# A change to a kernel

A Trainium2 kernel in raw Bass. Each change is traced through the code before it is run; then its result is given, and at the end why.

## The inputs

From the reference program:

~~~python
kernel_name = 'mk_audio_tower_d1_tok_audfeat768_r4_c40f69'
~~~

The reference program's inputs, by name, type and shape:

~~~text
x: float32 [64, 256, 192]
L0_tok_Wq: float32 [8, 16]
L0_tok_bq: float32 [8]
L0_tok_Wkv: float32 [16, 16]
L0_tok_bkv: float32 [8]
L0_attn_Wq: float32 [192, 768]
L0_attn_Wk: float32 [192, 192]
L0_attn_Wv: float32 [192, 192]
L0_attn_Wo: float32 [768, 192]
L0_ffn_in_weight: float32 [768, 192]
L0_ffn_in_bias: float32 [768]
L0_ffn_out_weight: float32 [768, 192]
~~~

## The kernel

This version passes the check below. Parts that the changes do not touch are left out, as marked.

~~~python
from contextlib import ExitStack
import numpy as np
import concourse.bass as bass
from concourse import mybir
ALU = mybir.AluOpType
ACT = mybir.ActivationFunctionType
F32 = mybir.dt.float32
F32R = mybir.dt.float32r
BF16 = mybir.dt.bfloat16
AX_X = mybir.AxisListType.X
P = 128
D = 192
D2 = D - P
DP = 2 * P
T = 16
T2 = T // 2
NH, NKV, HD = 12, 3, 64
REP = NH // NKV
DQ, DKV = NH * HD, NKV * HD
BANKW = 384
HALF = HD // 2
HID = 768
NM = HID // P
# ... lines 24 to 27 left out
SLOT = {h: h if h < 8 else (8, 9, 10, 11)[h - 8] for h in range(NH)}
# ... lines 29 to 47 left out
def program(nc, x, w_tok, b_tok, bq_row, w_att1, w_att2, wo, w_in1, w_in2, b_in, w_out,
            c_ident, c_rope_c, c_rope_s, c_rope_qc, c_rope_qs, c_mask, c_blk, out):
    NSEQ = x.shape[0]
    NP = NSEQ // 2
    with ExitStack() as ctx:
        def sb(name, shape, dt=F32):
            return ctx.enter_context(nc.sbuf_tensor(name, shape, dt))
        def sem(name):
            return ctx.enter_context(nc.semaphore(name))
        RING = [ctx.enter_context(nc.psum_tensor(f"ring{a}", [P, 1536], F32)) for a in range(2)]
        B6 = ctx.enter_context(nc.psum_tensor("bank6", [P, 512], F32))
        B7 = ctx.enter_context(nc.psum_tensor("bank7", [P, 512], F32))
# ... lines 60 to 66 stand in the diff
        bias_sc = sb("bias_sc", [P, 1])
        w_raw1, w_raw2 = sb("w_raw1", [P, 1152]), sb("w_raw2", [P, 1152])
        WH1, WL1, W2S = (sb(n, [P, 1152], F32R) for n in ("WH1", "WL1", "W2S"))
        wo_sb = sb("wo_sb", [P, NM, D])
        win_raw = sb("win_raw", [P, 2 * HID])
        FH1, FL1, F2S = (sb(n, [P, HID], F32R) for n in ("FH1", "FL1", "F2S"))
        b_hid, wout_sb = sb("b_hid", [P, NM]), sb("wout_sb", [P, NM, D])
# ... lines 74 to 76 left out
        t_q = sb("t_q", [P, 2, D])
        t_s, t_e, t_a, t_aT = (sb(n, [P, 2, P]) for n in ("t_s", "t_e", "t_a", "t_aT"))
        t_neg, t_sum, t_rs = (sb(n, [P, 2]) for n in ("t_neg", "t_sum", "t_rs"))
        t_v, h_next, h_cur = (sb(n, [P, 2, D]) for n in ("t_v", "h_next", "h_cur"))
        st1, mv1, ve1, rs1 = sb("st1", [P, 2, 6]), sb("mv1", [P, 2, 2]), sb("ve1", [P, 2]), sb("rs1", [P, 2])
        xn = sb("xn", [P, 2, DP])
        XH, XL = sb("XH", [P, 2, DP], F32R), sb("XL", [P, 2, DP], F32R)
        rot_c, rot_s = sb("rot_c", [P, 2, DQ + DKV]), sb("rot_s", [P, 2, DQ + DKV])
        q_tok, k_tok = sb("q_tok", [P, 2, DQ]), sb("k_tok", [P, 2, DP])
        qkT = sb("qkT", [P, 2, DQ + DP])
# ... lines 87 to 93 stand in the diff
        G, out_sb = sb("G", [P, NM, 2 * P]), sb("out_sb", [P, 2, D])
# ... lines 95 to 100 stand in the diff
        tqk_out, s_masked, s_max = (sem(n) for n in ("tqk_out", "s_masked", "s_max"))
        t_exp, t_rcp, t_norm = sem("t_exp"), sem("t_rcp"), sem("t_norm")
        aT_out, vq_out, h_out = sem("aT_out"), sem("vq_out"), sem("h_out")
        ln1_st, ln1_mv, ln1_ve, ln1_rs, xn_out = (
            sem(n) for n in ("ln1_st", "ln1_mv", "ln1_ve", "ln1_rs", "xn_out"))
        h_kept = sem("h_kept")
        xT_mm, XH_out, XL_out = sem("xT_mm"), sem("XH_out"), sem("XL_out")
        qkv_mm = sem("qkv_mm")
        rot_out = sem("rot_out")
        v_out, q_out = sem("v_out"), sem("q_out")
# ... lines 111 to 119 stand in the diff
        hid_mm = sem("hid_mm")
        gelu_out = sem("gelu_out")
        ffn_mm, res_out, stored = sem("ffn_mm"), sem("res_out"), sem("stored")
        x_dram = x.rearrange("s (i r) d -> s r i d", i=2)
        block = ctx.enter_context(nc.Block())
        def need(eng, s, value):
            if not isinstance(value, int) or value > 0:
                eng.wait_ge(s, value)
        def wait_apart(eng, passed, *waits):
            for s, v in waits:
                need(eng, s, v)
            eng.sem_inc(passed, 1)
# ... lines 132 to 140 left out
        def _(sp):
            for dst, src in ((wrep[:].rearrange("p j s -> p (j s)"), w_tok), (blk[:], c_blk), (bias_rows[:], b_tok),
                             (bqk_row[:, 0:P], bq_row)):
                sp.dma_start(dst, src).then_inc(s_w1, 16)
            def step(p, att, tok, ffn):
                if tok:
                    n = p + 1
                    need(sp, h_mm, n)
                    for a in range(2):
                        rows = x_dram[bass.ds(2 * n + a, 1)].rearrange("o r i d -> (o r) i d")
                        sp.dma_start(x_sb[:, :, a, :], rows).then_inc(x_loaded, 16)
                        sp.dma_start(x2_sb[:, :, a * D2:(a + 1) * D2], rows[:, :, P:D]).then_inc(x_loaded, 16)
                if ffn:
                    n = p - 1
                    sp.wait_ge(res_out, n + 1)
                    for k in range(2):
                        sp.dma_start(out[bass.ds(2 * n, 2), k * D2:(k + 1) * D2].rearrange("a r d -> r a d"),
                                     out_sb[(1 - k) * D2:(2 - k) * D2]).then_inc(stored, 16)
            step(-1, False, True, False)
            for dst, src in ((smask, c_mask), (ident, c_ident), (rope_c, c_rope_c), (rope_s, c_rope_s),
                             (rope_qc, c_rope_qc), (rope_qs, c_rope_qs)):
                sp.dma_start(dst[:], src).then_inc(s_const, 16)
# ... lines 163 to 168 left out
            sp.wait_ge(stored, 32 * NP)
        @block.scalar
        def _(act):
            act.wait_ge(x_loaded, 64)
            for dst, src in ((w_raw1, w_att1), (w_raw2, w_att2)):
                act.dma_start(dst[:], src).then_inc(s_w2, 16)
            for dst, src in ((win_raw[:, 0:HID], w_in1), (win_raw[:, HID:2 * HID], w_in2), (b_hid[:], b_in),
                             (wo_sb[:], wo.rearrange("(m r) d -> r m d", r=P)),
                             (wout_sb[:], w_out.rearrange("(m r) d -> r m d", r=P))):
                act.dma_start(dst, src).then_inc(s_w3, 16)
            act.wait_ge(s_w2, 16 * 2)
            nc.scalar.copy(WH1[:], w_raw1[:]).then_inc(s_hi, 1)
# ... lines 181 to 248 stand in the diff
                    if isinstance(p, int) and p == -1:
# ... lines 250 to 261 stand in the diff
                    wait_apart(pool, pool_passed, (ln2_mv, done))
                    nc.gpsimd.tensor_scalar(ve2[:, a:a + 1], mv2[:, a, 1:2], EPS, None, ALU.add).then_inc(ln2_ve, 1)
# ... lines 264 to 302 stand in the diff
                    pool.wait_ge(ln1_ve, n + 1)
# ... lines 304 to 309 stand in the diff
            dve.wait_ge(s_w1, 16 * 4)
            nc.vector.tensor_scalar(wrep[:, 0, :], wrep[:, 0, :], TOK_SCALE, None, ALU.mult).then_inc(s_scaled, 1)
            nc.vector.tensor_scalar(bias_sc[:], bias_rows[:, 0:1], TOK_SCALE, None, ALU.mult).then_inc(s_scaled, 1)
            nc.vector.tensor_scalar(bqk_row[:, 0:P], bqk_row[:, 0:P], TOK_SCALE, None, ALU.mult).then_inc(s_scaled, 1)
            nc.vector.memset(bqk_row[:, P:DP], 0.0).then_inc(s_scaled, 1)
            dve.wait_ge(s_scaled, 4)
            blk_v = blk[:].rearrange("p (b s) -> p b s", s=T2)
            for j, dst in ((0, bd_qk[:, 0:P // 2]), (1, bd_qk[:, P // 2:P]),
                           (2, bd_vqv[:, 0]), (0, bd_vqv[:, 1]), (2, bd_vqv[:, 2])):
                nc.vector.tensor_tensor(dst.rearrange("p (b s) -> p b s", s=T2), blk_v,
                                        wrep[:, j:j + 1, :].broadcast_to([P, 8, T2]), ALU.mult).then_inc(s_bd, 1)
            def attention_lo():
                dve.wait_ge(s_hi, 2)
                nc.vector.tensor_tensor(WL1[:], w_raw1[:], WH1[:].bitcast(F32), ALU.subtract).then_inc(s_lo, 1)
                nc.vector.tensor_tensor(W2S[D2:P, :], w_raw2[D2:P, :], W2S[D2:P, :].bitcast(F32),
                                        ALU.subtract).then_inc(s_lo, 1)
            def ffn_lo():
                dve.wait_ge(s_hi, 4)
                nc.vector.tensor_tensor(FL1[:], win_raw[:, 0:HID], FH1[:].bitcast(F32), ALU.subtract).then_inc(s_lo, 1)
                nc.vector.tensor_tensor(F2S[D2:P, :], win_raw[D2:P, HID:2 * HID], F2S[D2:P, :].bitcast(F32),
                                        ALU.subtract).then_inc(s_lo, 1)
            def stats(src, st, mv, a, s_st, s_mv, done):
                nc.vector.bn_stats(st[:, a, :], src[:, a, :]).then_inc(s_st, 1)
                wait_apart(dve, dve_passed, (s_st, done))
                nc.vector.bn_aggr(mv[:, a, :], st[:, a, :]).then_inc(s_mv, 1)
            def normalise(src, mean_var, rs, dst, a):
                nc.vector.tensor_scalar(dst[:, a, 0:D], src[:, a, :], mean_var[:, a, 0:1], rs[:, a:a + 1],
                                        ALU.subtract, ALU.mult)
                return nc.vector.tensor_scalar(dst[:, a, D:DP], src[:, a, P:D], mean_var[:, a, 0:1], rs[:, a:a + 1],
                                               ALU.subtract, ALU.mult)
            def step(p, att, tok, ffn):
                n = p + 1
                def rotate(a, banks):
                    if banks[0] == 0:
                        need(dve, q_out, 8 * (p - 1) + 4 * a + 4)
                    for b in banks:
                        heads = 6 if b < 2 else NKV
                        src = RING[a][:, 512 * b:512 * b + heads * HD]
                        c = slice(b * BANKW, b * BANKW + heads * HD)
                        dve.wait_ge(qkv_mm, 6 * p + 3 * a + b + 1)
                        cos_t, sin_t = (rope_qc, rope_qs) if b < 2 else (rope_c, rope_s)
                        cos = cos_t[:].rearrange("p (o d) -> p o d", o=1).broadcast_to([P, heads, HD])
                        sin = sin_t[:].rearrange("p (o t d) -> p o t d", o=1, t=2).broadcast_to([P, heads, 2, HALF])
                        nc.vector.tensor_tensor(rot_c[:, a, c].rearrange("p (h d) -> p h d", d=HD),
                                                src.rearrange("p (h d) -> p h d", d=HD), cos, ALU.mult)
                        nc.vector.tensor_tensor(rot_s[:, a, c].rearrange("p (h t d) -> p h t d", t=2, d=HALF),
                                                src.rearrange("p (h t d) -> p h t d", t=2, d=HALF)[:, :, ::-1, :],
                                                sin, ALU.mult).then_inc(rot_out, 1)
                def v_out_of_psum(a):
                    need(dve, pv_mm, 4 * (p - 1) + 2 * a + 2)
                    nc.vector.tensor_copy(v_tok[:, a], RING[a][:, 1024 + DKV:1024 + 2 * DKV]).then_inc(v_out, 1)
                def key_max(a):
                    for g in range(NKV):
                        dve.wait_ge(sc_mm, 6 * p + 3 * a + (2, 1, 3)[g])
                        nc.vector.tensor_reduce(
# ... lines 365 to 400 stand in the diff
                        dve.wait_ge(s_bd, 5)
# ... lines 402 to 411 stand in the diff
                    dve.wait_ge(s_mm, n + 1)
                    for a, bank in enumerate((B6, B7)):
                        nc.vector.tensor_tensor(t_s[:, a, :], bank[:, 2 * D:2 * D + P], smask[:],
                                                ALU.add).then_inc(s_masked, 1)
# ... lines 416 to 422 stand in the diff
                    dve.wait_ge(t_exp, 2 * n + 2)
                    nc.vector.reciprocal(t_rs[:], t_sum[:]).then_inc(t_rcp, 1)
                    dve.wait_ge(t_rcp, n + 1)
                    for a in range(2):
                        nc.vector.tensor_scalar(t_a[:, a, :], t_e[:, a, :], t_rs[:, a:a + 1], None,
# ... lines 428 to 433 stand in the diff
                    nc.vector.tensor_tensor(h_next[:], B6[:, 0:2 * D].rearrange("p (a d) -> p a d", a=2), t_q[:],
                                            ALU.add).then_inc(h_out, 1)
                    dve.wait_ge(h_out, n + 1)
                    for a in range(2):
                        nc.vector.bn_stats(st1[:, a, :], h_next[:, a, :]).then_inc(ln1_st, 1)
# ... lines 439 to 457 stand in the diff
                                            XH[:].rearrange("p a c -> p (a c)").bitcast(F32),
                                            ALU.subtract).then_inc(XL_out, 1)
                if att:
# ... lines 461 to 467 stand in the diff
            def group(out_ap, terms):
                for i, (lhsT, rhs) in enumerate(terms):
                    last = nc.tensor.matmul(out_ap, lhsT, rhs, start=(i == 0), stop=(i == len(terms) - 1))
                return last
# ... lines 472 to 478 stand in the diff
                    for b in banks:
                        c = slice(b * BANKW, (b + 1) * BANKW)
                        group(RING[a][:, 512 * b:512 * b + BANKW],
                              ((x1h, WH1[:, c]), (x1h, WL1[:, c]), (x1l, WH1[:, c]),
                               (x2h, W2S[:, c]), (x2l, W2S[:, c]))).then_inc(qkv_mm, 1)
                def qk_turned(a):
                    for t in range(8):
                        if t in (0, 3, 6):
                            pe.wait_ge(q_out, 8 * p + 4 * a + (1, 2, 4)[t // 3])
                        src = q_tok[:, a, t * P:(t + 1) * P] if t < 6 else k_tok[:, a, (t - 6) * P:(t - 5) * P]
                        last = nc.tensor.transpose(RING[a][:, t * P:(t + 1) * P], src, ident[:])
# ... lines 490 to 495 stand in the diff
                        last = nc.tensor.matmul(B6[:, a * D:(a + 1) * D], G[:, m, a * P:(a + 1) * P], wout_sb[:, m, :],
                                                start=(m == 0), stop=(m == NM - 1))
                    last.then_inc(ffn_mm, 1)
                def scores(a):
                    pe.wait_ge(qT_out, 4 * p + 2 * a + 2)
                    pe.wait_ge(v_out, 2 * p + a + 1)
                    for h in SCORE_ORDER:
                        t, half = divmod(HEADS.index(h), 2)
                        if h == 10:
                            pe.wait_ge(low_mm, 2 * p + a + 1)
                        rows, s, k0 = slice(half * HD, (half + 1) * HD), SLOT[h], DQ + (P if h >= 8 else 0)
                        last = nc.tensor.matmul(RING[a][:, s * P:(s + 1) * P], qkT[rows, a, t * P:(t + 1) * P],
                                                qkT[rows, a, k0:k0 + P], start=True, stop=True)
                        if h in BANK_ENDS:
# ... lines 510 to 523 stand in the diff
                            last = nc.tensor.matmul(RING[a][k * HD:(k + 1) * HD, 512 * b:512 * b + n_cols],
                                                    v_tok[:, a, g * HD:(g + 1) * HD], src, start=True, stop=True)
                        last.then_inc(pv_mm, 1)
                def ffn_first():
# ... lines 528 to 534 stand in the diff
                            c = slice(m * P, (m + 1) * P)
                            h1h, h2h = (HH[:, k].rearrange("p a t -> p (a t)") for k in range(2))
                            h1l, h2l = (HL[:, k].rearrange("p a t -> p (a t)") for k in range(2))
                            for i, (w, h) in enumerate(((FH1, h1h), (FL1, h1h), (F2S, h2h), (FH1, h1l), (F2S, h2l))):
                                if m == 0 and i == 3:
                                    pe.wait_ge(HL_out, p)
                                last = nc.tensor.matmul(bank[:, (m % 2) * DP:(m % 2 + 1) * DP], w[:, c], h,
                                                        start=(i == 0), stop=(i == 4))
                        last.then_inc(hid_mm, 1)
                qk_columns = (slice(1, 3), slice(0, 4, 3))
                def tok_qk_rest():
                    pe.wait_ge(x_loaded, 64 * (n + 1))
                    if isinstance(p, int) and p >= 0:
                        need(pe, XL_out, n)
                    for i in range(2):
# ... lines 550 to 556 stand in the diff
                            last = nc.tensor.matmul(dst, x_sb[:, i, a, 0:P], bd_qk[:], start=True, stop=True)
                    last.then_inc(qkT_mm, 1)
                def tok_v_scores():
                    pe.wait_ge(tqk_out, n + 1)
                    for i, bank in enumerate((B6, B7)):
                        nc.tensor.matmul(bank[:, 0:2 * D], bd_vqv[:, i:i + 2].rearrange("p b c -> p (b c)"),
                                         x_sb[:, i].rearrange("p a d -> p (a d)"), start=True, stop=True)
                    for a, bank in enumerate((B6, B7)):
                        own = slice(a * D2, (a + 1) * D2)
                        last = group(bank[:, 2 * D:2 * D + P], (
                            (qkT1[:, a, 0:P], qkT1[:, a, P:DP]), (qkT2[own, 0:P], qkT2[own, P:DP])))
# ... lines 568 to 573 stand in the diff
                        pe.wait_ge(t_norm, 2 * n + a + 1)
                        last = nc.tensor.transpose(B7[:, a * P:(a + 1) * P], t_a[:, a, :], ident[:])
                    last.then_inc(aT_mm, 1)
                def tok_h():
                    pe.wait_ge(aT_out, n + 1)
                    for a in range(2):
                        last = nc.tensor.matmul(B6[:, a * D:(a + 1) * D], t_aT[:, a, :], t_v[:, a, :],
                                                start=True, stop=True)
                    last.then_inc(h_mm, 1)
                def x_turned():
                    for a in range(2):
                        pe.wait_ge(xn_out, 2 * n + a + 1)
                        nc.tensor.transpose(B7[:, a * DP:a * DP + P], xn[:, a, 0:P], ident[:])
                        last = nc.tensor.transpose(B7[:, a * DP + P:(a + 1) * DP], xn[:, a, P:DP], ident[:])
# ... lines 588 to 605 stand in the diff
                if first == "tok":
                    pe.wait_ge(s_bd, 5)
                if first == "att":
                    pe.wait_ge(s_lo, 2)
                if first == "ffn":
                    pe.wait_ge(s_lo, 4)
                if att:
# ... lines 613 to 660 stand in the diff
    w_att = np.concatenate([Wq[:, order], Wk, Wv], axis=1)
    w_in = in_weight.T
    return {
# ... lines 664 to 691 left out
~~~

## The check

Each version is built for the chip and then run in the instruction-level simulator with its race detector on. The run must end, and the outputs must be finite and agree with the reference within bounds. A version can fail by a data race, a semaphore race, a deadlock, NaN or inf, wrong values, a read of memory that it has not written, or a refusal by the build. The simulator fills memory that was never written with NaN and refuses most reads of bytes that still belong to an earlier tile.

## Change 1, to the kernel above

~~~diff
--- before.py
+++ after.py
@@ -60,7 +60,7 @@
         ident, rope_c, rope_s = sb("ident", [P, P]), sb("rope_c", [P, HD]), sb("rope_s", [P, HD])
         rope_qc, rope_qs = sb("rope_qc", [P, HD]), sb("rope_qs", [P, HD])
         smask, blk = sb("smask", [P, P]), sb("blk", [P, P // 2])
-        half_neg, neg_one, warm = sb("half_neg", [P, 2]), sb("neg_one", [P, REP]), sb("warm", [P, 1])
+        half_neg, warm = sb("half_neg", [P, 2]), sb("warm", [P, 2])
         wrep = sb("wrep", [P, 3, T2])
         bd_qk, bd_vqv = sb("bd_qk", [P, P]), sb("bd_vqv", [P, 3, P // 2])
         bqk_row, bias_rows = sb("bqk_row", [P, DP]), sb("bias_rows", [P, 2])
@@ -87,7 +87,7 @@
         m_neg, e_sum, e_rcp = (sb(n, [P, 2, NH]) for n in ("m_neg", "e_sum", "e_rcp"))
         E, ET = sb("E", [P, 2, NH * P]), sb("ET", [P, 2, NH * P])
         v_tok, OT = sb("v_tok", [P, 2, DKV]), sb("OT", [P, 2, DQ])
-        h2 = sb("h2", [P, 2, D])
+        h2, h2_kept = sb("h2", [P, 2, D]), sb("h2_kept", [P, 2, D])
         st2, mv2, ve2, rs2 = sb("st2", [P, 2, 6]), sb("mv2", [P, 2, 2]), sb("ve2", [P, 2]), sb("rs2", [P, 2])
         hn = sb("hn", [P, 2, DP])
         HH, HL = sb("HH", [P, 2, 2, P], F32R), sb("HL", [P, 2, 2, P], F32R)
@@ -95,6 +95,7 @@
         s_const, s_w1, s_w2, s_w3 = sem("s_const"), sem("s_w1"), sem("s_w2"), sem("s_w3")
         s_scaled, s_bd, s_hi, s_lo, s_zero, s_warm = (
             sem(n) for n in ("s_scaled", "s_bd", "s_hi", "s_lo", "s_zero", "s_warm"))
+        s_warm_exp = sem("s_warm_exp")
         pool_passed, dve_passed = sem("pool_passed"), sem("dve_passed")
         x_loaded = sem("x_loaded")
         qkT_mm, s_mm, aT_mm, h_mm = (sem(n) for n in ("qkT_mm", "s_mm", "aT_mm", "h_mm"))
@@ -111,9 +112,9 @@
         qT_mm, qT_out = sem("qT_mm"), sem("qT_out")
         sc_mm, low_mm, max_out, exp_out = sem("sc_mm"), sem("low_mm"), sem("max_out"), sem("exp_out")
         rcp_out, prob_out = sem("rcp_out"), sem("prob_out")
-        ET_mm, ET_out = sem("ET_mm"), sem("ET_out")
+        ET_mm, ET_act, ET_dve = sem("ET_mm"), sem("ET_act"), sem("ET_dve")
         pv_mm, OT_out = sem("pv_mm"), sem("OT_out")
-        y_mm, h2_out = sem("y_mm"), sem("h2_out")
+        y_mm, h2_out, h2_copied = sem("y_mm"), sem("h2_out"), sem("h2_copied")
         ln2_st, ln2_mv, ln2_ve, ln2_rs, hn_out = (
             sem(n) for n in ("ln2_st", "ln2_mv", "ln2_ve", "ln2_rs", "hn_out"))
         hT_mm, HH_out, HL_out = sem("hT_mm"), sem("HH_out"), sem("HL_out")
@@ -181,68 +182,71 @@
             nc.scalar.copy(W2S[:], w_raw2[:]).then_inc(s_hi, 1)
             def step(p, att, tok, ffn):
                 n = p + 1
-                if ffn:
-                    act.wait_ge(hT_mm, p)
-                    nc.scalar.copy(HH[:].rearrange("p c a t -> p (c a t)"), B6[:]).then_inc(HH_out, 1)
                 def qk_turned(a):
                     for b in range(2):
                         c = slice(512 * b, 512 * (b + 1))
                         act.wait_ge(qT_mm, 4 * p + 2 * a + b + 1)
                         nc.scalar.copy(qkT[:, a, c], RING[a][:, c]).then_inc(qT_out, 1)
-                if ffn:
-                    act.wait_ge(s_warm, p)
-                    nc.scalar.activation(warm[:], warm[:], ACT.Gelu).then_inc(s_warm, 1)
-                if att:
-                    qk_turned(0)
-                if ffn:
-                    for m in range(NM):
-                        act.wait_ge(hid_mm, 3 * (p - 1) + m // 2 + 1)
-                        bank = (B7, B6, B7)[m // 2]
-                        nc.scalar.activation(G[:, m, :], bank[:, (m % 2) * DP:(m % 2 + 1) * DP], ACT.Gelu,
-                                             bias=b_hid[:, m:m + 1]).then_inc(gelu_out, 1)
-                if att:
-                    qk_turned(1)
                 def score_exp(a, g):
                     act.wait_ge(max_out, 6 * p + 3 * a + g + 1)
                     for s in range(REP * g, REP * (g + 1)):
                         last = nc.scalar.activation(E[:, a, s * P:(s + 1) * P], RING[a][:, s * P:(s + 1) * P], ACT.Exp,
                                                     bias=m_neg[:, a, s:s + 1], accum_out=e_sum[:, a, s:s + 1])
                     last.then_inc(exp_out, 1)
+                def late_probs_turned(g):
+                    act.wait_ge(ET_mm, 6 * p - 3 + g + 1)
+                    nc.scalar.copy(ET[:, 1, 512 * g:512 * (g + 1)],
+                                   RING[1][:, 512 * g:512 * (g + 1)]).then_inc(ET_act, 1)
+                def heads_out(a, q):
+                    for b, c in enumerate((slice(0, 512), slice(512, DQ))):
+                        act.wait_ge(pv_mm, 4 * q + 2 * a + b + 1)
+                        nc.scalar.copy(OT[:, a, c], RING[a][:, c]).then_inc(OT_out, 1)
+                def tok_vq(i, bank):
+                    act.wait_ge(s_masked, 2 * n + i + 1)
+                    for k, (dst, bias) in enumerate(((t_v, bias_rows[:, 1:2]), (t_q, bias_sc[:]))):
+                        r0 = (i ^ k) * (P // 2)
+                        rows = slice(r0, r0 + P // 2)
+                        nc.scalar.activation(dst[rows], bank[rows, 0:2 * D].rearrange("p (a d) -> p a d", a=2),
+                                             ACT.Identity, bias=bias[rows]).then_inc(vq_out, 1)
+                if ffn:
+                    late_probs_turned(0)
+                    late_probs_turned(2)
+                if att:
+                    qk_turned(0)
+                if ffn:
+                    heads_out(1, p - 1)
                 if att:
                     for g in range(NKV):
                         score_exp(0, g)
-                    score_exp(1, 0)
-                    score_exp(1, 1)
-                if tok:
+                if tok:
+                    if isinstance(p, int) and p == -1:
+                        act.wait_ge(s_scaled, 4)
+                    tok_vq(0, B6)
                     act.wait_ge(s_max, n + 1)
                     for a in range(2):
                         nc.scalar.activation(t_e[:, a, :], t_s[:, a, :], ACT.Exp, bias=t_neg[:, a:a + 1],
                                              accum_out=t_sum[:, a:a + 1]).then_inc(t_exp, 1)
-                    if isinstance(p, int) and p == -1:
-                        act.wait_ge(s_scaled, 4)
-                    for i, bank in enumerate((B6, B7)):
-                        act.wait_ge(s_masked, 2 * n + i + 1)
-                        for k, (dst, bias) in enumerate(((t_v, bias_rows[:, 1:2]), (t_q, bias_sc[:]))):
-                            r0 = (i ^ k) * (P // 2)
-                            rows = slice(r0, r0 + P // 2)
-                            nc.scalar.activation(dst[rows], bank[rows, 0:2 * D].rearrange("p (a d) -> p a d", a=2),
-                                                 ACT.Identity, bias=bias[rows]).then_inc(vq_out, 1)
-                if att:
-                    score_exp(1, 2)
+                    tok_vq(1, B7)
+                if ffn:
+                    act.wait_ge(hT_mm, p)
+                    nc.scalar.copy(HH[:].rearrange("p c a t -> p (c a t)"), B6[:]).then_inc(HH_out, 1)
+                    act.wait_ge(s_warm, p)
+                    nc.scalar.activation(warm[:, 0:1], warm[:, 0:1], ACT.Gelu).then_inc(s_warm, 1)
+                    for m in range(NM):
+                        act.wait_ge(hid_mm, 3 * (p - 1) + m // 2 + 1)
+                        bank = (B7, B6, B7)[m // 2]
+                        nc.scalar.activation(G[:, m, :], bank[:, (m % 2) * DP:(m % 2 + 1) * DP], ACT.Gelu,
+                                             bias=b_hid[:, m:m + 1]).then_inc(gelu_out, 1)
+                if att:
+                    heads_out(0, p)
                 if tok:
                     act.wait_ge(aT_mm, n + 1)
                     nc.scalar.copy(t_aT[:].rearrange("p a c -> p (a c)"), B7[:, 0:DP]).then_inc(aT_out, 1)
-                def heads_out(a):
-                    for b, c in enumerate((slice(0, 512), slice(512, DQ))):
-                        act.wait_ge(pv_mm, 4 * p + 2 * a + b + 1)
-                        nc.scalar.copy(OT[:, a, c], RING[a][:, c]).then_inc(OT_out, 1)
-                if att:
-                    for g in range(NKV):
-                        act.wait_ge(ET_mm, 6 * p + 3 + g + 1)
-                        nc.scalar.copy(ET[:, 1, 512 * g:512 * (g + 1)],
-                                       RING[1][:, 512 * g:512 * (g + 1)]).then_inc(ET_out, 1)
-                    heads_out(0)
-                    heads_out(1)
+                if att:
+                    qk_turned(1)
+                    act.wait_ge(s_warm_exp, p + 1)
+                    nc.scalar.activation(warm[:, 1:2], warm[:, 1:2], ACT.Exp).then_inc(s_warm_exp, 1)
+                    score_exp(1, 0)
                 if tok:
                     act.wait_ge(xT_mm, n + 1)
                     nc.scalar.copy(XH[:].rearrange("p a c -> p (a c)"), B7[:]).then_inc(XH_out, 1)
@@ -250,12 +254,15 @@
                         act.wait_ge(s_w3, 16 * 5)
                         nc.scalar.copy(FH1[:], win_raw[:, 0:HID]).then_inc(s_hi, 1)
                         nc.scalar.copy(F2S[:], win_raw[:, HID:2 * HID]).then_inc(s_hi, 1)
+                if att:
+                    score_exp(1, 1)
+                    score_exp(1, 2)
             run(act, step)
         @block.gpsimd
         def _(pool):
             nc.gpsimd.memset(half_neg[:], -0.5).then_inc(s_zero, 1)
-            nc.gpsimd.memset(warm[:], 0.0).then_inc(s_warm, 1)
-            nc.gpsimd.memset(neg_one[:], -1.0).then_inc(s_zero, 1)
+            nc.gpsimd.memset(warm[:, 0:1], 0.0).then_inc(s_warm, 1)
+            nc.gpsimd.memset(warm[:, 1:2], 0.0).then_inc(s_warm_exp, 1)
             def step(p, att, tok, ffn):
                 n = p + 1
                 def rstd2(done, a):
@@ -264,39 +271,44 @@
                     pool.wait_ge(ln2_ve, done)
                     nc.gpsimd.tensor_tensor(rs2[:, a:a + 1], ve2[:, a:a + 1], half_neg[:, 0:1],
                                             ALU.pow).then_inc(ln2_rs, 1)
+                def turned_in(a):
+                    need(pool, qT_mm, 4 * (p - 1) + 2 * a + 2)
+                    for b in range(3):
+                        pool.wait_ge(rot_out, 6 * p + 3 * a + b + 1)
+                        if b < 2:
+                            c = slice(b * BANKW, (b + 1) * BANKW)
+                            nc.gpsimd.tensor_tensor(q_tok[:, a, c], rot_c[:, a, c], rot_s[:, a, c],
+                                                    ALU.add).then_inc(q_out, 1)
+                        else:
+                            c = slice(DQ, DQ + 2 * HD)
+                            nc.gpsimd.tensor_tensor(k_tok[:, a, 0:2 * HD], rot_c[:, a, c], rot_s[:, a, c],
+                                                    ALU.add).then_inc(q_out, 1)
+                            c = slice(DQ + 2 * HD, DQ + DKV)
+                            kc, ks = (r[:, a, c].rearrange("p (o d) -> p o d", o=1).broadcast_to([P, 2, HD])
+                                      for r in (rot_c, rot_s))
+                            nc.gpsimd.tensor_tensor(k_tok[:, a, 2 * HD:].rearrange("p (o d) -> p o d", o=2),
+                                                    kc, ks, ALU.add).then_inc(q_out, 1)
+                def probs(a, g, q):
+                    pool.wait_ge(rcp_out, 6 * q + 3 * a + g + 1)
+                    e = E[:, a, 512 * g:512 * (g + 1)].rearrange("p (h k) -> p h k", h=REP)
+                    r = e_rcp[:, a, REP * g:REP * (g + 1)].rearrange("p (h o) -> p h o", o=1).broadcast_to([P, REP, P])
+                    nc.gpsimd.tensor_tensor(e, e, r, ALU.mult).then_inc(prob_out, 1)
+                if ffn:
+                    probs(1, 2, p - 1)
+                if att:
+                    turned_in(0)
                 if ffn:
                     rstd2(2 * p, 1)
                 if att:
-                    for a in range(2):
-                        need(pool, qT_mm, 4 * (p - 1) + 2 * a + 2)
-                        for b in range(3):
-                            pool.wait_ge(rot_out, 6 * p + 3 * a + b + 1)
-                            if b < 2:
-                                c = slice(b * BANKW, (b + 1) * BANKW)
-                                nc.gpsimd.tensor_tensor(q_tok[:, a, c], rot_c[:, a, c], rot_s[:, a, c],
-                                                        ALU.add).then_inc(q_out, 1)
-                            else:
-                                c = slice(DQ, DQ + 2 * HD)
-                                nc.gpsimd.tensor_tensor(k_tok[:, a, 0:2 * HD], rot_c[:, a, c], rot_s[:, a, c],
-                                                        ALU.add).then_inc(q_out, 1)
-                                c = slice(DQ + 2 * HD, DQ + DKV)
-                                kc, ks = (r[:, a, c].rearrange("p (o d) -> p o d", o=1).broadcast_to([P, 2, HD])
-                                          for r in (rot_c, rot_s))
-                                nc.gpsimd.tensor_tensor(k_tok[:, a, 2 * HD:].rearrange("p (o d) -> p o d", o=2),
-                                                        kc, ks, ALU.add).then_inc(q_out, 1)
                     wait_apart(pool, pool_passed, (h2_out, 2 * p))
                     nc.gpsimd.tensor_copy(h_cur[:], h_next[:]).then_inc(h_kept, 1)
-                    for a in range(2):
-                        for g in range(NKV):
-                            done, own = 6 * p + 3 * a + g + 1, slice(REP * g, REP * (g + 1))
-                            pool.wait_ge(exp_out, done)
-                            nc.gpsimd.tensor_tensor(e_rcp[:, a, own], e_sum[:, a, own], neg_one[:],
-                                                    ALU.pow).then_inc(rcp_out, 1)
-                            pool.wait_ge(rcp_out, done)
-                            probs = E[:, a, 512 * g:512 * (g + 1)].rearrange("p (h k) -> p h k", h=REP)
-                            nc.gpsimd.tensor_tensor(
-                                probs, probs, e_rcp[:, a, own].rearrange("p (h o) -> p h o", o=1)
-                                .broadcast_to([P, REP, P]), ALU.mult).then_inc(prob_out, 1)
+                if ffn:
+                    wait_apart(pool, pool_passed, (h2_out, 2 * p), (res_out, p - 1))
+                    nc.gpsimd.tensor_copy(h2_kept[:], h2[:]).then_inc(h2_copied, 1)
+                if att:
+                    for g in range(NKV):
+                        probs(0, g, p)
+                    turned_in(1)
                 if tok:
                     wait_apart(pool, pool_passed, (ln1_mv, 2 * n + 2))
                     nc.gpsimd.tensor_scalar(ve1[:], mv1[:, :, 1], EPS, None, ALU.add).then_inc(ln1_ve, 1)
@@ -304,6 +316,8 @@
                     nc.gpsimd.tensor_tensor(rs1[:], ve1[:], half_neg[:], ALU.pow).then_inc(ln1_rs, 1)
                 if att:
                     rstd2(2 * p + 1, 0)
+                    probs(1, 0, p)
+                    probs(1, 1, p)
             run(pool, step)
         @block.vector
         def _(dve):
@@ -365,36 +379,27 @@
                             m_neg[:, a, REP * g:REP * (g + 1)],
                             RING[a][:, 512 * g:512 * (g + 1)].rearrange("p (h k) -> p h k", k=P),
                             AX_X, ALU.max, negate=True).then_inc(max_out, 1)
-                def probs_turned(g):
-                    dve.wait_ge(ET_mm, 6 * p + g + 1)
-                    nc.vector.tensor_copy(ET[:, 0, 512 * g:512 * (g + 1)],
-                                          RING[0][:, 512 * g:512 * (g + 1)]).then_inc(ET_out, 1)
-                if ffn:
-                    dve.wait_ge(h2_out, 2 * p)
-                    stats(h2, st2, mv2, 1, ln2_st, ln2_mv, 2 * p)
-                if att:
-                    rotate(0, (0, 1))
-                if ffn:
-                    dve.wait_ge(ln2_rs, 2 * p)
-                    normalise(h2, mv2, rs2, hn, 1).then_inc(hn_out, 1)
-                if att:
-                    rotate(0, (2,))
+                def probs_turned(a, g, q):
+                    dve.wait_ge(ET_mm, 6 * q + 3 * a + g + 1)
+                    nc.vector.tensor_copy(ET[:, a, 512 * g:512 * (g + 1)],
+                                          RING[a][:, 512 * g:512 * (g + 1)]).then_inc(ET_dve, 1)
+                def sums_inverted(a, g, q):
+                    dve.wait_ge(exp_out, 6 * q + 3 * a + g + 1)
+                    own = slice(REP * g, REP * (g + 1))
+                    nc.vector.reciprocal(e_rcp[:, a, own], e_sum[:, a, own]).then_inc(rcp_out, 1)
+                def residual(a, done):
+                    dve.wait_ge(y_mm, done)
+                    nc.vector.tensor_tensor(h2[:, a, :], RING[a][:, 1024:1024 + D], h_cur[:, a, :],
+                                            ALU.add).then_inc(h2_out, 1)
+                    dve.wait_ge(h2_out, done)
+                    stats(h2, st2, mv2, a, ln2_st, ln2_mv, done)
+                if att:
+                    rotate(0, (0,))
+                if ffn:
+                    sums_inverted(1, 2, p - 1)
+                if att:
+                    rotate(0, (1, 2))
                     v_out_of_psum(0)
-                    rotate(1, (0,))
-                if ffn:
-                    dve.wait_ge(HH_out, p)
-                    nc.vector.tensor_tensor(HL[:].rearrange("p c a t -> p (c a t)"), B6[:],
-                                            HH[:].rearrange("p c a t -> p (c a t)").bitcast(F32),
-                                            ALU.subtract).then_inc(HL_out, 1)
-                if att:
-                    rotate(1, (1, 2))
-                    v_out_of_psum(1)
-                    key_max(0)
-                if ffn:
-                    dve.wait_ge(ffn_mm, 2 * p)
-                    need(dve, stored, 32 * (p - 1))
-                    nc.vector.tensor_tensor(out_sb[:], B6[:, 0:2 * D].rearrange("p (a d) -> p a d", a=2), h2[:],
-                                            ALU.add).then_inc(res_out, 1)
                 if tok:
                     dve.wait_ge(qkT_mm, n + 1)
                     if isinstance(p, int) and p == -1:
@@ -402,10 +407,20 @@
                     nc.vector.tensor_tensor(qkT1[:], B6[:].rearrange("p (a c) -> p a c", a=2),
                                             bqk_row[:].rearrange("p (o c) -> p o c", o=1).broadcast_to([P, 2, DP]), ALU.add)
                     nc.vector.tensor_tensor(qkT2[:], B7[:, 0:DP], bqk_row[:], ALU.add).then_inc(tqk_out, 1)
-                if att:
-                    key_max(1)
-                    probs_turned(0)
-                    probs_turned(1)
+                if ffn:
+                    probs_turned(1, 1, p - 1)
+                if att:
+                    key_max(0)
+                if ffn:
+                    residual(1, 2 * p)
+                if att:
+                    sums_inverted(0, 0, p)
+                    sums_inverted(0, 1, p)
+                if ffn:
+                    dve.wait_ge(ln2_rs, 2 * p)
+                    normalise(h2, mv2, rs2, hn, 1).then_inc(hn_out, 1)
+                if att:
+                    sums_inverted(0, 2, p)
                 if tok:
                     if isinstance(p, int) and p == -1:
                         dve.wait_ge(s_const, 16 * 6)
@@ -416,7 +431,15 @@
                     dve.wait_ge(s_masked, 2 * n + 2)
                     nc.vector.tensor_reduce(t_neg[:], t_s[:], AX_X, ALU.max, negate=True).then_inc(s_max, 1)
                 if att:
-                    probs_turned(2)
+                    rotate(1, (0, 1))
+                if ffn:
+                    dve.wait_ge(HH_out, p)
+                    nc.vector.tensor_tensor(HL[:].rearrange("p c a t -> p (c a t)"), B6[:],
+                                            HH[:].rearrange("p c a t -> p (c a t)").bitcast(F32),
+                                            ALU.subtract).then_inc(HL_out, 1)
+                if att:
+                    rotate(1, (2,))
+                    v_out_of_psum(1)
                 if tok:
                     if isinstance(p, int) and p == -1:
                         attention_lo()
@@ -428,6 +451,9 @@
                                                 ALU.mult).then_inc(t_norm, 1)
                 if isinstance(p, int) and p == 0:
                     ffn_lo()
+                if att:
+                    for g in range(NKV):
+                        probs_turned(0, g, p)
                 if tok:
                     dve.wait_ge(h_mm, n + 1)
                     need(dve, h_kept, n)
@@ -439,19 +465,17 @@
                     wait_apart(dve, dve_passed, (ln1_st, 2 * n + 2))
                     for a in range(2):
                         nc.vector.bn_aggr(mv1[:, a, :], st1[:, a, :]).then_inc(ln1_mv, 1)
+                if att:
+                    dve.wait_ge(h_kept, p + 1)
+                    need(dve, h2_copied, p)
+                    residual(0, 2 * p + 1)
+                if tok:
                     dve.wait_ge(ln1_rs, n + 1)
                     need(dve, xT_mm, n)
                     for a in range(2):
                         normalise(h_next, mv1, rs1, xn, a).then_inc(xn_out, 1)
-                def residual(a):
-                    dve.wait_ge(y_mm, 2 * p + a + 1)
-                    nc.vector.tensor_tensor(h2[:, a, :], RING[a][:, 1024:1024 + D], h_cur[:, a, :],
-                                            ALU.add).then_inc(h2_out, 1)
-                if att:
-                    dve.wait_ge(h_kept, p + 1)
-                    residual(0)
-                    dve.wait_ge(h2_out, 2 * p + 1)
-                    stats(h2, st2, mv2, 0, ln2_st, ln2_mv, 2 * p + 1)
+                if att:
+                    key_max(1)
                 if tok:
                     dve.wait_ge(XH_out, n + 1)
                     nc.vector.tensor_tensor(XL[:].rearrange("p a c -> p (a c)"), B7[:],
@@ -461,7 +485,15 @@
                     dve.wait_ge(ln2_rs, 2 * p + 1)
                     need(dve, hT_mm, p)
                     normalise(h2, mv2, rs2, hn, 0).then_inc(hn_out, 1)
-                    residual(1)
+                    sums_inverted(1, 0, p)
+                if ffn:
+                    dve.wait_ge(ffn_mm, 2 * p)
+                    need(dve, stored, 32 * (p - 1))
+                    dve.wait_ge(h2_copied, p)
+                    nc.vector.tensor_tensor(out_sb[:], B6[:, 0:2 * D].rearrange("p (a d) -> p a d", a=2), h2_kept[:],
+                                            ALU.add).then_inc(res_out, 1)
+                if att:
+                    sums_inverted(1, 1, p)
             run(dve, step)
         @block.tensor
         def _(pe):
@@ -472,7 +504,6 @@
             def step(p, att, tok, ffn):
                 n = p + 1
                 first = {-1: "tok", 0: "att", 1: "ffn"}.get(p) if isinstance(p, int) else None
-                toks_done = NP if isinstance(p, int) and p == NP else p + 1
                 def qkv(a, banks=range(3)):
                     need(pe, h2_out, 2 * (p - 1) + a + 1)
                     x1h, x2h, x1l, x2l = XH[:, a, 0:P], XH[:, a, P:DP], XL[:, a, 0:P], XL[:, a, P:DP]
@@ -490,6 +521,8 @@
                         if t % 4 == 3:
                             last.then_inc(qT_mm, 1)
                 def ffn_second(a):
+                    if tok and a == 0:
+                        pe.wait_ge(h_out, n + 1)
                     for m in range(NM):
                         if m in (0, 4):
                             pe.wait_ge(gelu_out, 6 * (p - 1) + (4 if m == 0 else 6))
@@ -510,14 +543,19 @@
                             last.then_inc(sc_mm, 1)
                         if h == 9:
                             last.then_inc(low_mm, 1)
-                def probs_turned(a, g):
-                    pe.wait_ge(prob_out, 6 * p + 3 * a + g + 1)
+                def probs_turned(a, g, q):
+                    pe.wait_ge(prob_out, 6 * q + 3 * a + g + 1)
                     for s in range(REP * g, REP * (g + 1)):
                         last = nc.tensor.transpose(RING[a][:, s * P:(s + 1) * P], E[:, a, s * P:(s + 1) * P], ident[:])
                     last.then_inc(ET_mm, 1)
-                def probs_v(a):
+                def probs_v(a, q):
                     for b, (cols, pair) in enumerate((((0, 512), (0, 1)), ((1024, 1280), (2, 2)))):
-                        pe.wait_ge(ET_out, 6 * p + 3 * a + 2 + b)
+                        if a == 0:
+                            pe.wait_ge(ET_dve, 4 * q + 2 + b)
+                        else:
+                            pe.wait_ge(ET_act, 2 * q + 1 + b)
+                            if b == 0:
+                                pe.wait_ge(ET_dve, 4 * q + 4)
                         n_cols = cols[1] - cols[0]
                         for k, g in enumerate(pair):
                             src = ET[:, a, cols[0] + k * n_cols:cols[1] + k * n_cols]
@@ -528,7 +566,10 @@
                     pe.wait_ge(HH_out, p)
                     for j, bank in enumerate((B7, B6, B7)):
                         if j == 0:
-                            pe.wait_ge(XL_out, toks_done)
+                            if tok:
+                                pe.wait_ge(vq_out, 4 * n + 4)
+                            else:
+                                pe.wait_ge(XL_out, NP)
                         if j == 2:
                             pe.wait_ge(gelu_out, 6 * (p - 1) + 2)
                         for m in (2 * j, 2 * j + 1):
@@ -550,7 +591,7 @@
                         dst = B7[:, 0:DP].rearrange("p (b c) -> p b c", b=4)[:, qk_columns[i]]
                         nc.tensor.matmul(dst, x2_sb[:, i], bd_qk[:], start=True, stop=True)
                 def tok_qk():
-                    need(pe, res_out, n - 1)
+                    need(pe, res_out, n - 2)
                     for i in range(2):
                         for a in range(2):
                             dst = B6[:, a * DP:(a + 1) * DP].rearrange("p (b c) -> p b c", b=4)[:, qk_columns[i]]
@@ -568,6 +609,8 @@
                     last.then_inc(s_mm, 1)
                 def tok_probs_turned():
                     pe.wait_ge(vq_out, 4 * n + 4)
+                    if ffn:
+                        pe.wait_ge(gelu_out, 6 * p)
                     if first == "tok":
                         pe.wait_ge(s_const, 16 * 6)
                     for a in range(2):
@@ -588,18 +631,21 @@
                     last.then_inc(xT_mm, 1)
                 def hn_turned():
                     pe.wait_ge(hn_out, 2 * p)
-                    pe.wait_ge(h_out, toks_done)
+                    if tok:
+                        pe.wait_ge(vq_out, 4 * n + 2)
+                    else:
+                        need(pe, res_out, p - 1)
                     for c in range(2):
                         for a in range(2):
                             last = nc.tensor.transpose(B6[:, (2 * c + a) * P:(2 * c + a + 1) * P],
                                                        hn[:, a, c * P:(c + 1) * P], ident[:])
                     last.then_inc(hT_mm, 1)
-                def output(a):
+                def output(a, q):
                     if first == "att":
                         pe.wait_ge(s_w3, 16 * 5)
                     for t in range(6):
                         if t % 4 == 0:
-                            pe.wait_ge(OT_out, 4 * p + 2 * a + t // 4 + 1)
+                            pe.wait_ge(OT_out, 4 * q + 2 * a + t // 4 + 1)
                         last = nc.tensor.matmul(RING[a][:, 1024:1024 + D], OT[:, a, t * P:(t + 1) * P], wo_sb[:, t, :],
                                                 start=(t == 0), stop=(t == 5))
                     last.then_inc(y_mm, 1)
@@ -613,48 +659,48 @@
                     pe.wait_ge(XH_out, p + 1)
                     pe.wait_ge(XL_out, p + 1)
                     qkv(0)
-                    qkv(1, (0, 1))
-                if ffn:
-                    hn_turned()
-                if att:
-                    qkv(1, (2,))
-                if att:
-                    qk_turned(0)
-                if ffn:
-                    ffn_first()
-                if att:
-                    qk_turned(1)
-                    scores(0)
-                if ffn:
-                    ffn_second(0)
-                    ffn_second(1)
                 if tok:
                     tok_qk_rest()
                     tok_qk()
-                if att:
+                if ffn:
+                    for g in range(NKV):
+                        probs_turned(1, g, p - 1)
+                if att:
+                    qk_turned(0)
+                if ffn:
+                    probs_v(1, p - 1)
+                if att:
+                    scores(0)
+                if ffn:
+                    output(1, p - 1)
+                if tok:
+                    tok_v_scores()
+                if att:
+                    qkv(1)
+                if ffn:
+                    hn_turned()
+                if att:
+                    for g in range(NKV):
+                        probs_turned(0, g, p)
+                if ffn:
+                    ffn_first()
+                if att:
+                    probs_v(0, p)
+                if tok:
+                    tok_probs_turned()
+                if att:
+                    qk_turned(1)
+                if tok:
+                    tok_h()
+                if att:
+                    output(0, p)
                     scores(1)
-                    probs_turned(0, 0)
-                    probs_turned(0, 1)
-                if tok:
-                    tok_v_scores()
-                if att:
-                    probs_turned(0, 2)
-                    probs_v(0)
-                if tok:
-                    tok_probs_turned()
-                if att:
-                    probs_turned(1, 0)
-                    probs_turned(1, 1)
-                if tok:
-                    tok_h()
-                if att:
-                    probs_turned(1, 2)
-                    output(0)
-                    probs_v(1)
+                if ffn:
+                    ffn_second(0)
                 if tok:
                     x_turned()
-                if att:
-                    output(1)
+                if ffn:
+                    ffn_second(1)
             run(pe, step)
 def laid_out(x, tok_Wq, tok_bq, tok_Wkv, tok_bkv, Wq, Wk, Wv, Wo, in_weight, in_bias, out_weight):
     order = [h * HD + d for h in HEADS for d in range(HD)]
~~~

### Trace

1. Hunks in order.
- `warm` becomes [P,2] and `neg_one` goes. `h2_kept`, `s_warm_exp`, `h2_copied` are new. `ET_out` splits into `ET_act` and `ET_dve`.
- ACT: new order. `late_probs_turned` and `heads_out(1, p-1)` move one step later, and `tok_vq` splits around `t_exp`.
- Pool: `probs` is separated from the reciprocal, `turned_in` is split by a, `h2_kept` is copied, and the `neg_one` memset leaves.
- DVE: `sums_inverted`, `probs_turned(a,g,q)`, `residual(a,done)`, `h2_kept` in the output sum.
- PE: half 1 of pair p-1 finishes in step p. New waits on B6 and B7 in `ffn_second`, `ffn_first`, `tok_qk`, `tok_probs_turned`, `hn_turned`.

2. Removed names. `neg_one` has no printed reader left. `s_zero` now ends at 1 instead of 2; no printed line waits on it. Lines 132-140 and 163-168 are left out, so nothing is claimed of them.

3. Warm-up cells. `memset(warm[:, 0:1])` gives s_warm 1, and step 1 waits 1. `warm[:, 1:2]` gives s_warm_exp 1; step 0 waits p+1 = 1 and leaves 2 for step 1. The two columns are disjoint and both written first.

4. Do the ET counts fit? DVE step 0 makes 1,2,3 with g=0..2 of half 0; step 1 makes 4 with `probs_turned(1,1,0)`, then 5,6,7. `probs_v(0,q)` waits 4q+2 and 4q+3. `probs_v(1,q)` waits 4q+4 on DVE, and 2q+1 then 2q+2 on ACT. ACT makes g=0 then g=2, awaiting ET_mm 6p-3+g+1, which is 6(p-1)+3+g+1. Writing ring bank 0 needs g=0 copied, and bank 1 needs g=1 copied; both are covered. Each semaphore has one incrementing engine.

5. Other counters over pairs. prob_out: step p makes 6(p-1)+6, then 6p+1..3, then 6p+4,5, in pool order. rcp_out follows the same order on DVE. exp_out on ACT is 6p+1..6. OT_out: `heads_out(1,p-1)` gives 4p-1 and 4p, then `heads_out(0,p)` gives 4p+1 and 4p+2. y_mm is 2p then 2p+1, and h2_out and hn_out match. All agree with their waits.

6. RING[1] carried across the step. `scores(1)` leaves 12 tiles. PE `probs_turned(1,g,p-1)` waits prob_out, hence exp_out and max_out. `output(1,p-1)` writes 1024:1216 after `ET_act` 2q+2, so g=2 has been copied. `qkv(1)` waits h2_out 2p, after DVE has read bank 2; banks 0 and 1 were read by `heads_out`, which `output` awaited through OT_out. `v_tok[:,1]` is rewritten only after pv_mm 4p. RING[0] closes the same way through h2_out 2p-1.

7. e_rcp, e_sum, E and m_neg. Could DVE overwrite `e_rcp[:,0]` while pool still reads the older one? `sums_inverted(0,g,p)` waits exp_out, which follows `scores(0)` on PE, which follows `probs_turned(0,g,p-1)`, whose wait is prob_out. The Trainium skill says matmuls start and complete in program order, so the chain holds. For (1,2) the same chain runs through `scores(1)`.

8. h2, h_cur, h2_kept. `residual(1,2p)` in step p reads the old h_cur; pool's copy waits h2_out 2p, so it comes after. Pool copies h2 to `h2_kept` after h2_out 2p and res_out p-1. `residual(0,2p+1)` overwrites `h2[:,0]` only after h2_copied p. `h2[:,1]` is overwritten next step, after that same wait. The output sum waits h2_copied p. DVE rewrites h_next after `need(dve, h_kept, n)`, and pool's count in step p is p+1 = n. At p=0 the h2_out wait is skipped, but pool has already passed rot_out for pair 0, which follows h_next.

9. B6 in step p.
- `tok_qk` waits res_out n-2 = p-1, the sum of step p-1. At p=0 that value is -1 and `need` skips it, but `qkv(0)` waited XH_out 1, which follows h_out.
- `tok_v_scores` waits tqk_out.
- `hn_turned` overwrites B6: vq_out 4n+2 means `tok_vq(0,B6)` is done, and that waited s_masked 2n+1, so DVE is off the bank too.
- HH is copied by ACT, then HL by DVE after HH_out. `ffn_first` reaches j=1 only after HL_out p.
- `tok_h` follows gelu_out 6p; `ffn_second(0)` waits h_out n+1.
- `ffn_second(1)` writes other columns as a whole group. Its start clears bits, not data, and the first group is already closed.
- In step NP-1 without tok, `hn_turned` needs res_out NP-2, exactly the last sum made.

10. B7 in step p. `tok_qk_rest` comes after XL_out p+1, already awaited ahead of `qkv(0)`. j=0 waits vq_out 4n+4, j=2 waits gelu +2, `tok_probs_turned` waits gelu_out 6p, and `x_turned` follows aT_out via `tok_h`. In steps NP-1 and NP, XL_out NP is reached. ACT and DVE together on one bank? `tok_vq(1,B7)` waits s_masked 2n+2; XL waits XH_out. Separate.

11. Deadlock over a middle step, first half.
- PE `probs_turned(1,2,p-1)` needs pool, which needs `sums_inverted(1,2,p-1)`. DVE reaches it after `rotate(0,(0,))`, and `qkv(0)` has issued.
- DVE tqk needs qkT_mm, issued ahead of the carried transposes.
- DVE `key_max(0)` needs `scores(0)`, which needs `probs_v(1)`, which needs `ET_dve` 4p, placed before `key_max(0)`.
- `residual(1)` needs `output(1)`, after `scores(0)` on PE and `heads_out(1)` on ACT. Pool `rstd2` follows and precedes `probs(0,g)`; DVE then normalises. `hn_turned` is freed by this and by `tok_vq(0)`.

12. Second half. `rotate(1,(0,1))` needs `qkv(1)`, which PE issues before `hn_turned`. HL comes before `rotate(1,(2,))`, which feeds only the later `qk_turned(1)`. PE `tok_probs_turned` needs t_norm and the gelus; ACT finishes them before `heads_out(0)`. DVE copies `ET[:,0]` before waiting h_mm. ACT waits for max of (1,0) before XH: `key_max(1)` stands after the xn normalise, which needs ln1_rs from pool, and pool has by then only `turned_in(1)` behind it. `scores(1)` precedes `x_turned`. XH then frees XL. `normalise(...,0)` needs `rstd2(2p+1,0)`, which pool does before `probs(1,0)`. No cycle shows.

13. Steps -1 and NP. ACT waits s_scaled 4 before using `bias_sc`; `tok_vq(0,B6)` waits s_masked 1, which DVE makes after s_const. In step NP only ffn parts run, on DVE `sums_inverted`, `probs_turned(1,1)`, residual, normalise, HL, output sum. `output(0,0)` at p=0 waits s_w3. `ffn_lo` at p=0 supplies s_lo 4 for p=1.

14. Operands and space. `reciprocal` on VectorE reads fp32 SBUF. Pool touches only SBUF (E, e_rcp, h2, h_next). Growth is about 1.5 KiB per partition; the large buffers come to roughly 165 KiB, far below 208.

15. Weighing. No fault was met. The riskiest new access is the delayed `h2` read into `h2_kept` against `residual(0, 2p+1)`, closed by `need(dve, h2_copied, p)`; next is `hn_turned` on B6, closed by vq_out 4n+2. What remains open is the unseen `run` and any hidden wait on `s_zero`. The forecast is a pass.

Verdict before the run: it passes the check (chance of passing: 87 in 100).

### Result

The version produced NaN or inf.

~~~text
NonfiniteError: dt.float32@warm_set+1:[[2, 128], [1, 1]]_acted has 128 nonfinite elements, 100%
~~~

## Trying a fix

The message names `warm` at offset 1 with pattern [[2, 128], [1, 1]]: column 1, one cell in each of 128 partitions, all 128 nonfinite. The change's line `nc.scalar.activation(warm[:, 1:2], warm[:, 1:2], ACT.Exp)` reads its own last result. From the memset 0.0 the cell runs 1, 2.718, 15.15, about 3.8e6; the fifth Exp exceeds fp32 and gives inf. The pair count is `NP = NSEQ // 2`, which is 32 for x of [64, 256, 192], so it reaches five. Gelu in column 0 is safe, since Gelu(0) stays 0. A repair must stop the feedback while keeping the warm-up Exp and its counts. A third column as output leaves the input at 0.0; writing into column 0 instead would disturb the Gelu cell. No other printed activation feeds itself.

~~~diff
--- before.py
+++ after.py
@@ -61,5 +61,5 @@
         rope_qc, rope_qs = sb("rope_qc", [P, HD]), sb("rope_qs", [P, HD])
         smask, blk = sb("smask", [P, P]), sb("blk", [P, P // 2])
-        half_neg, warm = sb("half_neg", [P, 2]), sb("warm", [P, 2])
+        half_neg, warm = sb("half_neg", [P, 2]), sb("warm", [P, 3])
         wrep = sb("wrep", [P, 3, T2])
         bd_qk, bd_vqv = sb("bd_qk", [P, P]), sb("bd_vqv", [P, 3, P // 2])
@@ -246,5 +246,5 @@
                     qk_turned(1)
                     act.wait_ge(s_warm_exp, p + 1)
-                    nc.scalar.activation(warm[:, 1:2], warm[:, 1:2], ACT.Exp).then_inc(s_warm_exp, 1)
+                    nc.scalar.activation(warm[:, 2:3], warm[:, 1:2], ACT.Exp).then_inc(s_warm_exp, 1)
                     score_exp(1, 0)
                 if tok:
~~~

Every warm-up Exp now reads 0.0 and writes 1.0, whatever the number of pairs. The `s_warm_exp` count is unchanged, so each write of column 2 still waits for the one before and for the memset of column 1. Column 2 has no reader, and the space grows by 4 bytes per partition. The remaining risk is a race or a wrong value later in the reordered pipeline, which the early stop may have hidden; the buffer chains recounted show none. Chance of passing: 90 in 100.

The patched version passed the check.

The run confirms that stopping the feedback ends the nonfinite values and that no later fault was hidden; the patched version was not run on a chip. It cures the fault, keeps the change's order and gives up only one more column. That the first run reached inf shows that at least five of these Exps ran.

## Why change 1 failed

The deciding rule, that no activation may produce a nonfinite value, comes from the check and its message. Before the change the only printed in-place warm-up was Gelu, held at its fixed point 0; Exp has none there. Only Exp itself reads the cell, and the Trainium skill's ScalarE page gives exp of +Inf as +Inf. So on a chip the inf would stay in that cell: only the checker objects.

The trace in hindsight. What step 3 states holds, but it stopped too early. It visited "`warm[:, 1:2]` gives s_warm_exp 1" and closed on semaphore counts, disjoint columns and a first write. It assumed without checking that the value held there stays harmless, and followed the cell only as far as step 1.

The printed line had the same access as source and destination, with no later memset, which is enough to call for following the values over more steps.

Step 14's "roughly 165 KiB" is unsupported too: the large buffers with printed shapes come to about 142 KiB, and some declarations are left out. That changes nothing in the verdict. Step 15 ranked buffer and bank reuse as the main risk and never considered values.

To carry over. When a change adds an activation that writes over its own input every step, iterate the function from the initial value over many trips: Gelu from 0 stays at 0, while Exp from 0 overflows fp32 on the fifth.
